# A change to a kernel

A Trainium2 kernel in raw Bass. Each change is traced through the code before it is run; then its result is given, and at the end why.

## The inputs

From the reference program:

~~~python
kernel_name = 'mk_adaln_d2_jaxref_r8_abd6d9'
~~~

The reference program's inputs, by name, type and shape:

~~~text
L0_attn_x: float32 [1, 1024, 256]
L0_attn_Wq: float32 [2048, 256]
L0_attn_Wk: float32 [512, 256]
L0_attn_Wv: float32 [512, 256]
L0_attn_Wo: float32 [256, 2048]
L0_attn_q_scale: float32 [128]
L0_attn_k_scale: float32 [128]
L0_ffn_w_gate: float32 [256, 64]
L0_ffn_w_shared_up: float32 [256, 128]
L0_ffn_w_shared_down: float32 [64, 256]
L0_ffn_w_up: float32 [64, 256, 64]
L0_ffn_w_down: float32 [64, 32, 256]
L0_c: float32 [1, 256]
L0_wmod: float32 [256, 1536]
L1_attn_log_A_diag: float32 [128]
L1_attn_B_mat: float32 [128, 256]
L1_attn_C_mat: float32 [256, 128]
L1_attn_D_vec: float32 [256]
L1_attn_ln_w: float32 [256]
L1_attn_ln_b: float32 [256]
L1_ffn_gate_weight: float32 [8, 256]
L1_ffn_gate_up_proj: float32 [8, 1024, 256]
L1_ffn_down_proj: float32 [8, 256, 512]
L1_c: float32 [1, 256]
L1_wmod: float32 [256, 1536]
~~~

## The kernel

This version passes the check below. Parts that the changes do not touch are left out, as marked.

~~~python
import concourse.bass as bass
from concourse import mybir
from contextlib import ExitStack
F32 = mybir.dt.float32
F32R = mybir.dt.float32r
BF16 = mybir.dt.bfloat16
I32 = mybir.dt.int32
U32 = mybir.dt.uint32
ALU = mybir.AluOpType
ACT = mybir.ActivationFunctionType
AX = mybir.AxisListType
P = 128
T, D = 1024, 256
NT = T // P
# ... lines 15 to 18 left out
E1, H1, TOPK1 = 8, 512, 2
EPT0 = P // H0
IT0 = E0 // EPT0
NSTATE = 128
QKV = HPG * HD + 2 * HD
PAIRS = TOPK1 * NT
SLOTS1 = P
NBE = 8
# ... lines 27 to 32 stand in the diff
NB1 = NBE + NBL
NXG = 6
NYO = 3
UNUSED = 4096
MASKED = -1e30
EPS_Q = 1e-6
EPS_LN = 1e-5
RSQRT_SEED = float(0x5F3759DF)
# ... lines 41 to 102 left out
def norm_part_at(n):
    for half in range(PHASES):
        s = n - (FIRST if half == 0 else PHASE * (half - 1))
        part = s - (5 if half % 2 or half == 0 else 8)
# ... lines 107 to 109 left out
def bank_plan():
    order, at, groups, needed, first_unit, whole_head = [], {}, 0, {}, {}, {}
    for n in range(FIRST, LAST):
        row = at.setdefault(n, [])
        def take(kind, index, detail=None):
            row.append((kind, index, detail, len(order)))
            order.append((kind, index))
        for k, u, j0, nb in prob_blocks_at(n):
            take("p", groups, (k, u, j0, nb))
# ... lines 119 to 124 left out
        for kind, index in projection_at(n):
# ... lines 126 to 147 left out
        if (m // HPG) % 2:
            free += [NP * m + 1, NP * m + 3]
        else:
            free.append(NP * m + 3)
    return base, free
# ... lines 153 to 159 stand in the diff
    def keep(name, shape, dt=F32):
        return ctx.enter_context(nc.sbuf_tensor(name, shape, dt))
    with ctx:
        x = keep("x", [P, NT, D])
        ident = keep("ident", [P, P])
# ... lines 165 to 169 left out
        iota128 = keep("iota128", [P, NB1])
        row_id = keep("row_id", [P, 1])
# ... lines 172 to 174 left out
        gates = keep("gates", [P, 4, D])
# ... lines 176 to 186 left out
        def stage(*specs):
            with ExitStack() as s:
                return [s.enter_context(nc.sbuf_tensor(name, shape, dt)) for name, shape, dt in specs]
        (hT_hi, hT_lo) = stage(("hT_hi", [P, KC, T], F32R), ("hT_lo", [P, KC, T], F32R))
        (xg, xgT, hidT, yo) = stage(
            ("xg", [P, NXG, D], F32), ("xgT", [P, 2, KC, SLOTS1], F32), ("hidT", [P, 2, H1 // P, SLOTS1], F32),
            ("yo", [P, NYO, D], F32))
        keep("under_hT", [P, 2 * KC * T])
        first_layer = ExitStack()
        def weights(name, shape, dt=F32):
            return first_layer.enter_context(nc.sbuf_tensor(name, shape, dt))
        wqkv_hi = weights("wqkv_hi", [P, KC, QKV], F32R)
        (wqkv_raw,) = stage(("wqkv_raw", [P, KC, QKV], F32))
        (wqkv_lo,) = stage(("wqkv_lo", [P, KC, QKV], F32R))
# ... lines 201 to 213 left out
        (wo_raw,) = stage(("wo_raw", [P, HPG, D], F32))
        (wo_lo,) = stage(("wo_lo", [P, HPG, D], F32R))
        weights("under_wo", [P, HPG, D])
        (v_hi, v_lo, prob, pT_hi, pT_lo, oT_hi, oT_lo, r_sb, o_f, mx, negb, rsum, rinv, rqs, gabs) = stage(
            ("v_hi", [P, 16, HD], F32R), ("v_lo", [P, 16, HD], F32R),
            ("prob", [P, 3, T], F32),
# ... lines 220 to 224 left out
        _, wmod, _, hT_a, _, xn_a, wmod1_t = stage(
            ("beside_v", [P, 16 * 256], F32), ("wmod", [P, KC, 6 * D], F32), ("beside_pT", [P, 16 * 256], F32),
            ("hT_a", [P, KC, T], F32), ("beside_pT_lo", [P, 16 * 256], F32), ("xn_a", [P, NT, D], F32),
            ("wmod1_t", [P, KC, 6 * D], F32))
        first_layer.close()
        HT = NT // 2
        xn_h = keep("xn_h", [P, HT, D])
        hT_h = keep("hT_h", [P, KC, 512])
        key = keep("key", [P, HT, E0])
        sig = keep("sig", [P, HT, E0])
        sel = keep("sel", [P, HT, E0])
        eq = keep("eq", [P, HT, E0])
        ws = keep("ws", [P, HT, E0])
        wc = keep("wc", [P, HT, E0])
# ... lines 239 to 244 left out
        wT = keep("wT", [E0, 512])
        w_sp, wbc, fa, _, _, _, fc, hid_hi, hid_lo = stage(
            ("w_sp", [P, NW, 2, 6 * P], F32R), ("wbc", [P, NC0, 512], F32), ("fa", [P, 2, 512], F32),
            ("beside_expert", [P, 2 * 256], F32), ("last_expert", [P, 8 * 256], F32), ("beside_fa", [P, 2, 512], F32),
            ("fc", [P, 2, 512], F32), ("hid_hi", [P, 2, 512], F32R), ("hid_lo", [P, 2, 512], F32R))
# ... lines 250 to 256 stand in the diff
            ("fill_top", [P, 8], F32), ("taken", [P, E1], F32),
            ("ends", [P, 4, E1], F32), ("count_i", [P, 2, E1], I32), ("pos_i", [P, 2, PAIRS], I32),
# ... lines 259 to 268 stand in the diff
        wgate1 = keep("wgate1", [P, KC, E1])
        bT = keep("bT", [P, KC, NSTATE])
        cT = keep("cT", [P, D])
        hs = keep("hs", [P, T])
# ... lines 273 to 283 left out
        ps = ctx.enter_context(nc.psum_tensor("ps", [P, 8, 512], F32))
        (setup_loaded, x_loaded, consts_ready, c_tanh, c_ready, mod_done, mod_ready, vec_step, ln_normed,
# ... lines 286 to 289 left out
         wo_scaled, y_added, kv_projected, key_sums, keys_copied, q_sums, r_spread, r_copied, o_normed) = [sem(n) for n in (
# ... lines 291 to 295 left out
            "wo_scaled y_added kv_projected key_sums keys_copied q_sums r_spread r_copied o_normed").split()]
        (gate_loaded, logits_done, logits_exp, shifted, sel_ready, counted, wc_ready,
         wc_transposed, wT_ready, wT_stored, w_ready, up_done, silu_done, gated, weighted,
         hid_hi_done, hid_lo_done, down_done, ssm_loaded, a_step, u_done, scanned, hc_done, z_ready,
         z_transposed, stored) = [sem(n) for n in (
            "gate_loaded logits_done logits_exp shifted sel_ready counted wc_ready "
            "wc_transposed wT_ready wT_stored w_ready up_done silu_done gated weighted "
            "hid_hi_done hid_lo_done down_done ssm_loaded a_step u_done scanned hc_done z_ready "
            "z_transposed stored").split()]
        w_raw_in = [sem(f"w_raw_in{b}") for b in range(NW)]
        wbc_in = [sem(f"wbc_in{b}") for b in range(NC0)]
# ... lines 307 to 319 stand in the diff
        rest_mod_loaded = sem("rest_mod_loaded")
        mod1_loaded = sem("mod1_loaded")
        mod_copied = sem("mod_copied")
        banks_marked = sem("banks_marked")
        x_in_sum = sem("x_in_sum")
        gate_up_done = sem("gate_up_done")
        places_ready = sem("places_ready")
        first_rows_stored = sem("first_rows_stored")
        c_loaded = sem("c_loaded")
        scales_loaded = sem("scales_loaded")
        x_rest_loaded = sem("x_rest_loaded")
        gates0_ready = sem("gates0_ready")
        cols_done = sem("cols_done")
        cols_copied = sem("cols_copied")
        sums_read = sem("sums_read")
        shift_ready = sem("shift_ready")
        rows_normed = sem("rows_normed")
        key_copied = sem("key_copied")
# ... lines 338 to 344 stand in the diff
            return range(4 * h, 4 * h + 4)
        block = ctx.enter_context(nc.Block())
        @block.sync
        def _(sp):
            sp.dma_start(ccol[:], c_d).then_inc(c_loaded, 16)
            sp.dma_start(wmod[:, :, 0:2 * D], wmod_d[:, 0, :, 0:2 * D]).then_inc(first_mod_loaded, 16)
            sp.dma_start(const[:], const_d).then_inc(setup_loaded, 16)
            sp.dma_start(wqkv_raw[:], w_attn_d[0]).then_inc(wqkv_raw_in, 16)
            sp.dma_start(qks[:], qk_scale_d).then_inc(scales_loaded, 16)
            sp.dma_start(wmod[:, :, 2 * D:], wmod_d[:, 0, :, 2 * D:]).then_inc(rest_mod_loaded, 16)
            sp.dma_start(wo_raw[:], w_out_d[0]).then_inc(wo_raw_in, 16)
            sp.dma_start(wmod1_t[:], wmod_d[:, 1, :, :]).then_inc(mod1_loaded, 16)
            for g in range(NG):
                if g < NG - 1:
                    sp.wait_ge(projected, g * NT + NT)
                    sp.dma_start(wqkv_raw[:], w_attn_d[g + 1]).then_inc(wqkv_raw_in, 16)
                if g > 0:
                    sp.wait_ge(wo_done, g * 4)
                    sp.dma_start(wo_raw[:], w_out_d[g]).then_inc(wo_raw_in, 16)
            def load_weights(u):
                if u >= NW:
                    sp.wait_ge(down_done, u - NW + 1)
                sp.dma_start(w_raw[:, u % NW, 1, :], ffn0_d[u % (1 + IT0)]).then_inc(w_raw_in[u % NW], 16)
            def load_gate_up(e):
                sp.dma_start(wgu[:, e, :], gate_up_d[:, e, :]).then_inc(w1_loaded, 16)
            rows0 = wt0_d.rearrange("(i e) t -> i e t", e=EPT0)
            combine_loads = [0]
            def load_combine(u):
# ... lines 373 to 375 left out
                if k >= NC0:
                    sp.wait_ge(weighted, weighted_by(k - NC0))
                sp.wait_ge(wT_stored, 16 * h + 16)
                sp.dma_start(wbc[:, k % NC0, :], rows0[i - 1][:, 512 * h:512 * h + 512].unsqueeze(1).to_broadcast(
                    [EPT0, H0, 512])).then_inc(wbc_in[k % NC0], 16)
            sp.wait_ge(scored, STEPS - PHASE)
            sp.wait_ge(square_sums, PHASES * 4)
            sp.wait_ge(key_sums, PHASES * 4)
            sp.dma_start(wgate[:], gate0_d).then_inc(gate_loaded, 16)
            for u in range(3):
                load_weights(u)
            sp.wait_ge(scored, STEPS)
            for u in range(3, 4):
                load_weights(u)
            sp.wait_ge(y_added, 4 * NG)
# ... lines 391 to 394 left out
            sp.dma_start(svec[:], ssm_vec_d).then_inc(ssm_loaded, 16)
            sp.dma_start(bT[:], bmat_d).then_inc(ssm_loaded, 16)
            sp.dma_start(cT[:], cmat_d).then_inc(ssm_loaded, 16)
            sp.dma_start(lnwb[:], lnwb_d.unsqueeze(0).to_broadcast([P, 2, D])).then_inc(ssm_loaded, 16)
            sp.dma_start(wgate1[:], gate1_d).then_inc(ssm_loaded, 16)
            for u in range(4, UNITS):
# ... lines 401 to 404 left out
                if 6 <= u < 6 + 3 * E1 and u % 3 == 0:
                    e = (u - 6) // 3
                    sp.dma_start(wdn[:, e, :, :], down1_d[:, e, :, :]).then_inc(w1_loaded, 16)
                if u == 28:
                    load_gate_up(7)
            for e in range(3):
                sp.wait_ge(down_done, UNITS - 4 + e)
                load_gate_up(e)
            sp.wait_ge(weighted, UNITS)
            load_gate_up(5)
            load_gate_up(6)
# ... lines 416 to 433 stand in the diff
            pool.wait_ge(one_ready, 1)
            def split(raw, hi, lo, raw_in, value, high, high_value, ready):
                pool.wait_ge(raw_in, value)
                nc.gpsimd.tensor_tensor(hi, raw, one[:].to_broadcast(list(raw.shape)) if len(raw.shape) == 2 else
                                        one[:].unsqueeze(2).to_broadcast(list(raw.shape)),
                                        ALU.mult).then_inc(high, 1)
                pool.wait_ge(high, high_value)
                nc.gpsimd.tensor_tensor(lo, raw, hi, ALU.subtract).then_inc(ready, 1)
            def outputs_low(m):
                pool.wait_ge(oT_hi_done, m + 1)
                nc.gpsimd.tensor_tensor(oT_lo[:, m % HPG, :], o_f[:], oT_hi[:, m % HPG, :],
                                        ALU.subtract).then_inc(oT_lo_done, 1)
            def normalise_keys(half):
                pool.wait_ge(keys_copied, 4 * half + 4)
                pool.wait_ge(qk_norm_step, half * NORM_STEPS + NORM_STEPS - 1)
                nc.gpsimd.tensor_tensor(k_f[:], k_f[:], rs_y[:, 16:20].unsqueeze(2).to_broadcast([P, 4, HD]),
                                        ALU.mult).then_inc(k_normed, 1)
            def output_weights(g):
                pool.wait_ge(gates0_ready, 1)
                pool.wait_ge(wo_raw_in, 16 * g + 16)
                nc.gpsimd.tensor_tensor(wo_raw[:], wo_raw[:], gates[:, 0:1, :].to_broadcast([P, HPG, D]),
                                        ALU.mult).then_inc(wo_scaled, 1)
                pool.wait_ge(wo_scaled, g + 1)
                split(wo_raw[:], wo_hi[:], wo_lo[:], wo_raw_in, 16 * g + 16, wo_high, g + 1, wo_ready)
            def scale_down(u):
                b = u % NW
                pool.wait_ge(w_raw_in[b], 16 * (u // NW) + 16)
                nc.gpsimd.tensor_tensor(w_raw[:, b, 1, 4 * P:], w_raw[:, b, 1, 4 * P:], gates[:, 1, :],
                                        ALU.mult).then_inc(w_scaled, 1)
            def weights_low(u):
                b = u % NW
                pool.wait_ge(w_high, u + 1)
                nc.gpsimd.tensor_tensor(w_sp[:, b, 1, :], w_raw[:, b, 1, :], w_sp[:, b, 0, :],
                                        ALU.subtract).then_inc(w_ready, 1)
            def shifted_rows(h):
                pool.wait_ge(gates1_ready, 2)
                pool.wait_ge(x_kept, 2 * h + 2)
                nc.gpsimd.tensor_tensor(x_b[:, 4 * h:4 * h + 4, :], x[:, 4 * h:4 * h + 4, :],
                                        lnwb[:, 1:2, :].to_broadcast([P, HT, D]), ALU.add).then_inc(x_shifted, 1)
            pool.wait_ge(wqkv_high, 1)
            for cols in (slice(HPG * HD, QKV), slice(0, HPG * HD)):
                nc.gpsimd.tensor_tensor(wqkv_lo[:, :, cols], wqkv_raw[:, :, cols], wqkv_hi[:, :, cols],
                                        ALU.subtract).then_inc(wqkv_ready, 1)
            normalise_keys(0)
            for g in range(NG):
# ... lines 479 to 483 left out
                if g < NG - 1:
                    split(wqkv_raw[:], wqkv_hi[:], wqkv_lo[:], wqkv_raw_in, 16 * g + 32, wqkv_high, g + 2, wqkv_ready)
# ... lines 486 to 508 left out
            def gather(b):
                if b >= NXG:
                    pool.wait_ge(xg_transposed, b - NXG + 1)
                nc.gpsimd.indirect_dma_start(
                    out=xg[:, b % NXG, :], out_offset=None, in_=first_rows1_d if b < NBE else rows1_d,
                    in_offset=bass.IndirectOffsetOnAxis(ap=token_i[:, b:b + 1], axis=0)
                ).then_inc(xg_in[b % NXG], 16)
            def scatter(b):
# ... lines 517 to 525 stand in the diff
            for b in range(NXG):
                if b == 3:
                    pool.wait_ge(ln_normed, NT + 2)
                    shifted_rows(1)
                gather(b)
            for b in range(NB1):
                scatter(b)
                if b == FIRST_LATE:
                    pool.wait_ge(slots_ready, 2)
                    pool.wait_ge(rows_stored, 32)
                    for c in range(NBE, b + NXG):
                        gather(c)
                if b + NXG < (NBE if b < FIRST_LATE else NB1):
                    gather(b + NXG)
        @block.scalar
        def _(act):
# ... lines 542 to 551 left out
            nc.scalar.activation(iota128[:], const[:, 3 * P:3 * P + NB1], ACT.Copy, scale=float(SLOTS1))
            nc.scalar.activation(row_id[:], const[:, 4 * P:4 * P + 1], ACT.Copy)
            nc.scalar.activation(iota[:], const[:, 3 * P:4 * P], ACT.Copy).then_inc(consts_ready, 1)
            def modulate_input(hf, kc):
                act.wait_ge(mod_ready, 1)
                b = 2 * hf + kc
                act.wait_ge(ln_transposed, b + 1)
                cols = hT_a[:, kc, hf * 512:hf * 512 + 512]
                nc.scalar.activation(cols, ps[:, INPUT_BANKS[hf][kc], :], ACT.Identity, bias=modc[:, 0, kc:kc + 1],
                                     scale=opc[:, 0, 2 + kc:3 + kc]).then_inc(h_full, 1)
                act.wait_ge(h_full, b + 1)
                nc.scalar.activation(hT_hi[:, kc, hf * 512:hf * 512 + 512], cols, ACT.Copy).then_inc(h_hi, 1)
# ... lines 564 to 571 left out
            rows1 = rows1_d.rearrange("(t p) d -> p t d", p=P)
            def store_rows(h, act_count):
# ... lines 574 to 579 left out
                act.dma_start(rows1[:, 4 * h:4 * h + 4, :], xn_r[:, 4 * h:4 * h + 4, :]).then_inc(rows_stored, 16)
# ... lines 581 to 589 left out
            def combine_out(h, bank):
# ... lines 591 to 595 left out
                act.dma_start(wt0_d[:, 512 * h:512 * h + 512], wT[:]).then_inc(wT_stored, 16)
# ... lines 597 to 615 left out
            def probs_high(index, detail, place):
                k, u, j0, nb = detail
# ... lines 618 to 784 left out
            for b in range(NB1 + 1):
                if b < NB1:
# ... lines 787 to 789 left out
                    nc.scalar.activation(fa1[:, b % 2, :], ps[:, GATE1, :], ACT.Silu).then_inc(fa1_done, 1)
# ... lines 791 to 803 left out
        def _(dve):
            steps = [0]
            def link(ins):
                steps[0] += 1
                ins.then_inc(vec_step, 1)
                dve.wait_ge(vec_step, steps[0])
# ... lines 810 to 846 left out
            def normalise(src, dst, tiles):
                for t in tiles:
                    nc.vector.tensor_scalar(dst[:, t % dst.shape[1], :], src(t), mv[:, t, 0:1], rs_y[:, LNC + t:LNC + t + 1],
                                            ALU.subtract, ALU.mult).then_inc(ln_normed, 1)
# ... lines 851 to 856 left out
            def input_low(count, src, kc, s):
                dve.wait_ge(h_hi, count)
                nc.vector.tensor_tensor(hT_lo[:, kc, s], src, hT_hi[:, kc, s], ALU.subtract).then_inc(h_lo, 1)
# ... lines 860 to 866 left out
            nc.vector.tensor_copy(csb[:], csil[:].unsqueeze(2).to_broadcast([P, 4, P])).then_inc(c_ready, 1)
# ... lines 868 to 878 left out
            nc.vector.tensor_scalar(opc[:, 0, 0:4], ps[:, 0, 0:4], 1.0, None, ALU.add).then_inc(mod_ready, 1)
# ... lines 880 to 887 left out
            nc.vector.tensor_scalar(opc[:, 0, 4:8], ps[:, 2, 0:4], 1.0, None, ALU.add).then_inc(cols_copied, 1)
# ... lines 889 to 922 left out
            def probs_low(index, detail, place):
                k, u, j0, nb = detail
# ... lines 925 to 928 left out
                nc.vector.tensor_tensor(pT_lo[dst],
                                        ps[:, ROTATING[place % 3], 0:nb * P].rearrange("p (j t) -> p j t", j=nb),
                                        pT_hi[dst], ALU.subtract).then_inc(pT_lo_done, 1)
            def keys_values(j, bank):
# ... lines 933 to 936 left out
                nc.vector.tensor_tensor(v_lo[:, j % 16, :], ps[:, bank, HD:2 * HD], v_hi[:, j % 16, :],
                                        ALU.subtract).then_inc(kv_copied, 1)
# ... lines 939 to 942 left out
            def queries_low(j, bank):
# ... lines 944 to 947 left out
                nc.vector.scalar_tensor_tensor(
                    qT_lo[c][:, :, t * P:(t + 1) * P], ps[:, bank, :].rearrange("p (h t) -> p h t", h=HPG),
                    qks[:, 0:1], qT_hi[c][:, :, t * P:(t + 1) * P], ALU.mult, ALU.subtract).then_inc(qT_lo_done, 1)
            def keys_low(half, bank):
                dve.wait_ge(kT_hi_done, half + 1)
                nc.vector.scalar_tensor_tensor(kT_lo[:, half % 3, :], ps[:, bank, :], qks[:, 1:2],
                                               kT_hi[:, half % 3, :], ALU.mult, ALU.subtract).then_inc(kT_lo_done, 1)
            def add_output(y, bank):
                dve.wait_ge(wo_done, y + 1)
                t0 = 2 * (y % 4)
                nc.vector.tensor_tensor(x[:, t0:t0 + 2, :], x[:, t0:t0 + 2, :],
                                        ps[:, bank, :].rearrange("p (r d) -> p r d", r=2), ALU.add).then_inc(y_added, 1)
# ... lines 960 to 970 left out
            def chosen_experts(h):
                last = top[:, 0:HT, TOPK0 - 1:TOPK0].to_broadcast([P, HT, E0])
# ... lines 973 to 995 left out
            for n in range(FIRST, LAST):
# ... lines 997 to 1057 left out
                if n == 0:
                    dve.wait_ge(cols_done, 2)
                    nc.vector.tensor_copy(modc[:, 1, :], ps[:, 3, 0:8])
                    nc.vector.tensor_scalar(opc[:, 1, :], ps[:, 3, 0:8], 1.0, None, ALU.add).then_inc(cols_copied, 1)
# ... lines 1062 to 1087 left out
            def gated_low(u):
                dve.wait_ge(hid_hi_done, u + 1)
                nc.vector.tensor_tensor(hid_lo[:, u % 2, :], fc[:, u % 2, :], hid_hi[:, u % 2, :],
                                        ALU.subtract).then_inc(hid_lo_done, 1)
# ... lines 1092 to 1102 left out
            def scan(h):
                dve.wait_ge(a_step, 2)
                dve.wait_ge(u_done, h + 1)
                nc.vector.tensor_tensor_scan(hs[:, h * 512:h * 512 + 512], a_disc[:].to_broadcast([P, 512]),
                                             ps[:, SUMS[h], :], 0.0 if h == 0 else hs[:, 511:512], ALU.mult,
                                             ALU.add).then_inc(scanned, 1)
                dve.wait_ge(scanned, h + 1)
            def state_rows(h):
                for mc in range(KC):
                    dve.wait_ge(hc_done, 2 * h + mc + 1)
                    nc.vector.scalar_tensor_tensor(zT[:, mc, :], hT_h[:, mc, :], opd[:, mc:mc + 1],
                                                   ps[:, SUMS[h] + 1 - mc, :], ALU.mult, ALU.add).then_inc(z_ready, 1)
            def state_stats(h):
                link(stats(sums_of(h), tiles_of(h), lambda t: dve.wait_ge(z_transposed, 2 * h + (t % 4) // 2 + 1)))
            def state_weighted(h):
                for t in tiles_of(h):
                    ins = nc.vector.scalar_tensor_tensor(xn_h[:, t % 4, :], sums_of(h)(t), mv[:, t, 0:1], lnwb[:, 0, :],
                                                         ALU.subtract, ALU.mult)
                link(ins)
            def state_added(h):
                dve.wait_ge(x_shifted, h + 1)
# ... lines 1124 to 1130 stand in the diff
                dve.wait_ge(logits_done, 3 + h)
                lg = ps[:, bank, 0:HT * E1].rearrange("p (t e) -> p t e", t=HT)
                link(nc.vector.reduce_max(rsm[:, 0, s], lg, AX.X))
                nc.vector.tensor_tensor(sig1[:, s, :], lg, rsm[:, 0, s].unsqueeze(2).to_broadcast(shape),
                                        ALU.subtract).then_inc(shifted, 1)
            def route(h):
                s = slice(4 * h, 4 * h + 4)
                shape = [P, HT, E1]
# ... lines 1139 to 1141 left out
                link(nc.vector.tensor_tensor(key1[:, s, :], key1[:, s, :],
                                             rsm[:, 1, s].unsqueeze(2).to_broadcast(shape), ALU.mult))
# ... lines 1144 to 1150 left out
                experts = iota[:, 0:E1].unsqueeze(1).to_broadcast(shape)
                for k in range(TOPK1):
                    ins = nc.vector.tensor_tensor(chosen[:, s, k, :], experts, topf[:, s, k:k + 1].to_broadcast(shape),
                                                  ALU.is_equal)
                link(ins)
                nc.vector.tensor_tensor(sel_b[:, s, 0:E1], chosen[:, s, 0, :], chosen[:, s, 1, :],
                                        ALU.add).then_inc(chosen_ready, 1)
                link(nc.vector.tensor_tensor(rsm[:, 2, s], top[:, s, 0], top[:, s, 1], ALU.add))
                link(nc.vector.reciprocal(rsm[:, 2, s], rsm[:, 2, s]))
                link(nc.vector.tensor_tensor(wpair[:, :, s], top[:, s, 0:TOPK1].rearrange("p t k -> p k t"),
                                             rsm[:, 2, s].unsqueeze(1).to_broadcast([P, TOPK1, HT]), ALU.mult))
            def earlier(i, tiles):
                return ps[:, ROUTE1[i], tiles[0] * E1:(tiles[-1] + 1) * E1].rearrange("p (t e) -> p t e", e=E1)
            def block_starts(sizes):
                link(nc.vector.tensor_tensor_scan(ends[:, 1, :], one[:].to_broadcast([P, E1]), sizes, 0.0, ALU.mult,
                                                  ALU.add))
                link(nc.vector.tensor_tensor(ends[:, 2, :], ends[:, 1, :], sizes, ALU.subtract))
            def early_blocks():
                dve.wait_ge(counted1, 1)
                total = ps[:, ROUTE1[0], NT * E1:(NT + 1) * E1]
# ... lines 1171 to 1187 left out
                shape = [P, HT, E1]
# ... lines 1189 to 1192 left out
            def late_blocks():
# ... lines 1194 to 1202 left out
                shape = [P, NT, E1]
                link(nc.vector.tensor_tensor(out1, earlier(1, tiles), taken[:].unsqueeze(1).to_broadcast(shape), ALU.is_lt))
                link(nc.vector.scalar_tensor_tensor(place1, out1, float(UNUSED), earlier(1, tiles), ALU.mult, ALU.add))
                link(nc.vector.tensor_tensor(place1, place1, ends[:, 2:3, :].to_broadcast(shape), ALU.add))
            def pair_places(nt):
                for k in range(TOPK1):
                    ins = nc.vector.tensor_tensor(placed[:, 0:nt, k, :], chosen[:, 0:nt, k, :], place1[:, 0:nt, :],
                                                  ALU.mult)
                link(ins)
                np_ = TOPK1 * nt
                link(nc.vector.reduce_sum(at_pair[:, 0:np_], placed[:, 0:nt, :, :].rearrange("p t k e -> p (t k) e"),
                                          AX.X))
                link(nc.vector.tensor_copy(pos_i[:, 0, 0:np_], at_pair[:, 0:np_]))
                link(nc.vector.tensor_scalar(pos_i[:, 1, 0:np_], pos_i[:, 0, 0:np_], SLOTS1 - 1, None,
                                             ALU.bitwise_and))
                link(nc.vector.tensor_copy(in_block[:, 0:np_], pos_i[:, 1, 0:np_]))
                link(nc.vector.tensor_tensor(block_at[:, 0:np_], at_pair[:, 0:np_], in_block[:, 0:np_], ALU.subtract))
            def pair_map(nt, nb):
                np_ = TOPK1 * nt
                link(nc.vector.tensor_tensor(block_eq[:, 0:np_, 0:nb],
                                             iota128[:, 0:nb].unsqueeze(1).to_broadcast([P, np_, nb]),
                                             block_at[:, 0:np_].unsqueeze(2).to_broadcast([P, np_, nb]), ALU.is_equal))
                nc.vector.tensor_scalar(block_hot[:, 0:np_, 0:nb], block_eq[:, 0:np_, 0:nb], row_id[:, 0:1], None,
                                        ALU.mult)
                for k in range(TOPK1):
                    pair_no = iota[:, 1 + k * NT:1 + k * NT + nt].unsqueeze(2).to_broadcast([P, nt, nb])
                    nc.vector.tensor_tensor(
                        block_hot[:, 0:np_, NBL:NBL + nb].rearrange("p (t k) n -> p t k n", k=TOPK1)[:, :, k, :],
                        block_eq[:, 0:np_, 0:nb].rearrange("p (t k) n -> p t k n", k=TOPK1)[:, :, k, :],
                        pair_no, ALU.mult)
                nc.vector.tensor_tensor(slot_hot[:, 0:np_, :], iota[:].unsqueeze(1).to_broadcast([P, np_, SLOTS1]),
                                        in_block[:, 0:np_].unsqueeze(2).to_broadcast([P, np_, SLOTS1]),
                                        ALU.is_equal).then_inc(map_ready, 1)
            def owners(nb, b0):
                link(nc.vector.tensor_tensor(block_end[:, 0:nb, :], ends[:, 1:2, :].to_broadcast([P, nb, E1]),
                                             iota128[:, 0:nb].unsqueeze(2).to_broadcast([P, nb, E1]), ALU.is_le))
                link(nc.vector.reduce_sum(owner[:, 0:nb], block_end[:, 0:nb, :], AX.X))
                nc.vector.tensor_scalar(owner_i[:, b0:b0 + nb], owner[:, 0:nb], float(E1 - 1), None,
                                        ALU.min).then_inc(owners_ready, 1)
            def slots(i, nb, b0):
                dve.wait_ge(mapped, i + 1)
                cd, hits = code[:, 0:nb], ps[:, ROUTE1[i], MAP_AT[i]:MAP_AT[i] + 2 * nb]
                link(nc.vector.tensor_copy(cd, hits[:, 0:nb]))
                link(nc.vector.scalar_tensor_tensor(cd, hits[:, nb:2 * nb], float(P), cd, ALU.mult, ALU.add))
# ... lines 1247 to 1255 stand in the diff
                    variances(tiles_of(1))
                    cubic_step(tiles_of(1))
                if u == 2:
                    newton_step(tiles_of(1))
                    shifts(tiles_of(1))
# ... lines 1261 to 1266 left out
                if u == 11:
                    expert_flags(1)
                if u == 12:
                    sigmoids(1)
                if u == 13:
# ... lines 1272 to 1277 stand in the diff
                    nc.vector.tensor_tensor(lnwb[:], lnwb[:], gates[:, 2:3, :].to_broadcast([P, 2, D]),
                                            ALU.mult).then_inc(gates1_ready, 1)
                if u == 18:
                    layer_out_stats(0)
                if u == 19:
# ... lines 1283 to 1309 left out
                if u == 33:
                    pair_places(HT)
# ... lines 1312 to 1315 left out
            def expert_hidden(b):
# ... lines 1317 to 1319 left out
                    dve.wait_ge(hid_transposed, b - 1)
                nc.vector.tensor_tensor(hid1[:, b % 2, :], fa1[:, b % 2, :], ps[:, VALUE1, :],
                                        ALU.mult).then_inc(hid1_done, 1)
            def expert_out(b):
# ... lines 1324 to 1331 stand in the diff
            variances(tiles_of(1))
            root_steps(tiles_of(1))
            shifts(tiles_of(1))
# ... lines 1335 to 1343 stand in the diff
            state_weighted(1)
            state_added(1)
            expert_hidden(1)
            expert_out(0)
# ... lines 1348 to 1362 left out
            pair_map(NT, NBL)
            expert_hidden(5)
            owners(NBL, NBE)
            expert_out(4)
            slots(1, NBL, NBE)
# ... lines 1368 to 1383 stand in the diff
                nc.tensor.matmul(out, w_hi_, m_hi, start=start, stop=False, skip_group_check=True)
                nc.tensor.matmul(out, w_hi_, m_lo, start=False, stop=False, skip_group_check=True)
                return nc.tensor.matmul(out, w_lo_, m_hi, start=False, stop=stop, skip_group_check=True)
            def transpose_input(hf):
                pe.wait_ge(ln_normed, 4 * hf + 4)
                for kc in range(KC):
                    for t in range(4):
                        ins = nc.tensor.transpose(ps[:, INPUT_BANKS[hf][kc], t * P:(t + 1) * P],
                                                  xn_a[:, 4 * hf + t, kc * P:(kc + 1) * P], ident[:])
                    ins.then_inc(ln_transposed, 1)
            def transpose_rows(rows, t0, kc, bank):
                for t in range(HT):
# ... lines 1396 to 1398 left out
            def mod_columns(w, layer, bank, col, kinds):
                for i, kind in enumerate(kinds):
                    for mc in range(KC):
                        j = col + KC * i + mc
                        for kc in range(KC):
                            ins = nc.tensor.matmul(ps[:, bank, j:j + 1],
                                                   w[kc][:, kind * D + mc * P:kind * D + (mc + 1) * P],
                                                   csil[:, 2 * layer + kc:2 * layer + kc + 1],
                                                   start=(kc == 0), stop=(kc == KC - 1), skip_group_check=True)
                return ins
            def gate_rows(w, layer, bank):
                for i, kind in enumerate((2, 5)):
                    for kc in range(KC):
                        ins = nc.tensor.matmul(ps[:, bank, i * D:(i + 1) * D], csb[:, 2 * layer + kc, :],
                                               w[kc][:, kind * D:(kind + 1) * D],
                                               start=(kc == 0), stop=(kc == KC - 1), skip_group_check=True)
# ... lines 1415 to 1454 left out
            def scores(n):
# ... lines 1456 to 1470 left out
                nc.tensor.matmul(ps[:, pair + c, kw - P:kw], ident_b[:], mask_b[:], start=False, stop=True,
                                 skip_group_check=True).then_inc(scored, 1)
            def transpose_probs(index, detail, place):
                k, u, j0, nb = detail
# ... lines 1475 to 1522 left out
            def mark_banks(h):
                for b in range(SUMS[h], SUMS[h] + 2):
                    for t in range(4):
                        ins = nc.tensor.matmul(ps[:, b, t * P:(t + 1) * P], ident_b[:], mask_b[:], start=(t == 0), stop=(t == 3),
                                               skip_group_check=True)
# ... lines 1528 to 1656 left out
            def count_pairs(h):
                pe.wait_ge(chosen_ready, h + 1)
                bank = ROUTE1[h]
                last = 4 * h + 3
# ... lines 1661 to 1712 left out
            def map_slots(i, nt, nb):
                pe.wait_ge(map_ready, i + 1)
                hits = ps[:, ROUTE1[i], MAP_AT[i]:MAP_AT[i] + 2 * nb].rearrange("p (a n) -> p a n", a=2)
                np_ = TOPK1 * nt
                for j in range(np_):
                    ins = nc.tensor.matmul(hits, slot_hot[:, j, :],
                                           block_hot[:, j, :].rearrange("p (a n) -> p a n", a=2)[:, :, 0:nb],
# ... lines 1720 to 1725 stand in the diff
            pe.wait_ge(x_kept, 4)
            both_rows(xn_h, 0, 1)
            def tokens(b):
                pe.wait_ge(xg_in[b % NXG], 16 * (b // NXG + 1))
                if b >= 1:
# ... lines 1731 to 1735 left out
            def half_up(b, e, v, bank, ready):
                for kc in range(KC):
                    c = kc * 2 * H1 + v * H1
                    ins = nc.tensor.matmul(ps[:, bank, :], xgT[:, b % 2, kc, :],
                                           wgu[:, bass.ds(e, 1), c:c + H1].rearrange("p a c -> p (a c)"),
                                           start=(kc == 0), stop=(kc == KC - 1))
                ins.then_inc(ready, 1)
            def hidden(b):
# ... lines 1744 to 1746 left out
                for c in range(H1 // P):
                    ins = nc.tensor.transpose(ps[:, HIDDEN1, c * P:(c + 1) * P], hid1[:, b % 2, c * P:(c + 1) * P], ident[:])
                ins.then_inc(hid_transposed, 1)
            def down1(b, e):
                pe.wait_ge(hidT_ready, b + 1)
                if b >= 1:
                    pe.wait_ge(y_ready, b)
                for c in range(H1 // P):
                    ins = nc.tensor.matmul(ps[:, DOWN1, 0:D], hidT[:, b % 2, c, :],
                                           wdn[:, bass.ds(e, 1), c, :].rearrange("p a d -> p (a d)"),
                                           start=(c == 0), stop=(c == H1 // P - 1))
# ... lines 1758 to 1763 stand in the diff
            for b in range(NB1 + 1):
                if b < NB1:
                    if b == NBE:
                        pe.wait_ge(owners_ready, 2)
                    e = pe.value_load(owner_i[0:1, b:b + 1], min_val=0, max_val=E1 - 1)
                    pe.wait_ge(xgT_ready, KC * (b + 1))
                    if b >= 1:
# ... lines 1771 to 1776 stand in the diff
                if b > 0:
                    hidden(b - 1)
                if b + 1 < NB1:
                    tokens(b + 1)
                if b == 4:
# ... lines 1782 to 1786 left out
                if b < NB1:
# ... lines 1788 to 1798 left out
def kernel(L0_attn_x, L0_attn_Wq, L0_attn_Wk, L0_attn_Wv, L0_attn_Wo, L0_attn_q_scale, L0_attn_k_scale,
# ... lines 1800 to 1810 left out
    for g in range(NG):
        rows = slice(g * HPG * HD, (g + 1) * HPG * HD)
        kv = slice(g * HD, (g + 1) * HD)
        cols = np.concatenate([a(L0_attn_Wq)[rows].T, a(L0_attn_Wk)[kv].T, a(L0_attn_Wv)[kv].T], axis=1)
        w_attn.append(k_on_partitions(cols))
        w_out.append(a(L0_attn_Wo)[:, rows].T.reshape(HPG, HD, D).transpose(1, 0, 2))
    def hidden_tile(gate, value, down):
        gv = np.stack([gate.reshape(KC, P, P), value.reshape(KC, P, P)], axis=1)
        return np.concatenate([gv.transpose(2, 0, 1, 3).reshape(P, 4 * P), down], axis=1)
    up = a(L0_ffn_w_shared_up)
    pad = np.zeros((D, P - HS), up.dtype)
    ffn0 = [hidden_tile(np.concatenate([up[:, HS:], pad], axis=1), np.concatenate([up[:, :HS], pad], axis=1),
                        np.concatenate([a(L0_ffn_w_shared_down), np.zeros((P - HS, D), up.dtype)], axis=0))]
# ... lines 1824 to 1827 left out
    gate_up = a(L1_ffn_gate_up_proj).transpose(0, 2, 1).reshape(E1, KC, P, 2 * H1).transpose(2, 0, 1, 3)
    down1 = a(L1_ffn_down_proj).transpose(0, 2, 1).reshape(E1, H1 // P, P, D).transpose(2, 0, 1, 3)
    n = np.arange(P)
    const = np.concatenate([np.eye(P), np.where(n[None, :] > n[:, None], MASKED, 0.0), n[:, None] < n[None, :],
                            np.broadcast_to(n, (P, P)), n[:, None]], axis=1).astype(np.float32)
    ins = {
        "x": a(L0_attn_x).reshape(T, D),
        "w_attn": np.stack(w_attn), "w_out": np.stack(w_out),
        "qk_scale": np.stack([a(L0_attn_q_scale), a(L0_attn_k_scale)], axis=1),
        "gate0": k_on_partitions(a(L0_ffn_w_gate)), "ffn0": np.stack(ffn0),
        "c": np.concatenate([a(L0_c).reshape(KC, P).T, a(L1_c).reshape(KC, P).T], axis=1),
        "wmod": np.stack([k_on_partitions(a(L0_wmod)), k_on_partitions(a(L1_wmod))], axis=1),
        "const": const,
        "ssm_vec": np.concatenate([a(L1_attn_log_A_diag)[:, None], a(L1_attn_D_vec).reshape(KC, P).T], axis=1),
        "bmat": k_on_partitions(a(L1_attn_B_mat).T), "cmat": a(L1_attn_C_mat).T,
        "lnwb": np.stack([a(L1_attn_ln_w), a(L1_attn_ln_b)]),
        "gate1": k_on_partitions(a(L1_ffn_gate_weight).T), "gate_up1": gate_up.reshape(P, E1, KC * 2 * H1),
        "down1": down1,
    }
    ins = {k: np.ascontiguousarray(v) for k, v in ins.items()}
    nc = bacc.Bacc("TRN2", target_bir_lowering=False, num_devices=1)
    aps = [nc.dram_tensor("in_" + k, v.shape, F32, kind="ExternalInput").ap() for k, v in ins.items()]
    out = nc.dram_tensor("out", (T, D), F32, kind="ExternalOutput").ap()
# ... lines 1851 to 1857 stand in the diff
~~~

## The check

Each version is built for the chip and then run in the instruction-level simulator with its race detector on. The run must end, and the outputs must be finite and agree with the reference within bounds. A version can fail by a data race, a semaphore race, a deadlock, NaN or inf, wrong values, a read of memory that it has not written, or a refusal by the build. The simulator fills memory that was never written with NaN and refuses most reads of bytes that still belong to an earlier tile.

## Change 1, to the kernel above

~~~diff
--- before.py
+++ after.py
@@ -27,6 +27,7 @@
 LEFT_OVER = 256
 FIRST_LATE = 4
 MAP_AT = (128, 256)
+WEIGHTS_AT = (320, 352)
 TOKENS1, HIDDEN1, DOWN1, GATE1, VALUE1 = 0, 1, 2, 4, 5
 ROUTE1 = (1, 3)
 NBL = (T // 2 * TOPK1 + LEFT_OVER + E1 * (SLOTS1 - 1)) // SLOTS1
@@ -153,7 +154,7 @@
 UNIT_BASE, UNIT_FREE = unit_plan()
 NORM_STEPS = 3 + 3 * NEWTON
 def program(nc, x_d, w_attn_d, w_out_d, qk_scale_d, gate0_d, ffn0_d, c_d, wmod_d, const_d,
-            ssm_vec_d, bmat_d, cmat_d, lnwb_d, gate1_d, gate_up_d, down1_d, out_d, wt0_d, rows1_d, first_rows1_d, pairs1_d):
+            ssm_vec_d, bmat_d, cmat_d, lnwb_d, gate1_d, gate_up_d, down1_d, out_d, wt0_d, rows1_d, first_rows1_d, sums1_d):
     ctx = ExitStack()
     def sem(name):
         return ctx.enter_context(nc.semaphore(name))
@@ -250,7 +251,8 @@
         (w_raw,) = stage(("w_raw", [P, NW, 2, 6 * P], F32))
         (wgu, chosen, placed, at_pair, fill, fill_key, picked, fill_top, taken,
          ends, count_i, pos_i, in_block, block_at, block_end, owner, code, token_f, empty, token_i, pair_i, owner_i,
-         wpair, fa1, hid1, _, slot_hot, block_hot, block_eq) = stage(
+         wpair, wslot, spare_row, fa1, hid1, _, slot_hot, block_hot, block_eq,
+         pw_top, pw_rest, block_w) = stage(
             ("wgu", [P, E1, KC * 2 * H1], F32),
             ("chosen", [P, NT, TOPK1, E1], F32), ("placed", [P, NT, TOPK1, E1], F32), ("at_pair", [P, PAIRS], F32),
             ("fill", [P, E1, 4], F32), ("fill_key", [P, E1, 4], F32), ("picked", [P, E1, 4], F32),
@@ -259,10 +261,11 @@
             ("in_block", [P, PAIRS], F32), ("block_at", [P, PAIRS], F32), ("block_end", [P, NBL, E1], F32),
             ("owner", [P, NBL], F32), ("code", [P, NBL], F32), ("token_f", [P, NBL], I32), ("empty", [P, NBL], F32),
             ("token_i", [P, NB1], I32), ("pair_i", [P, NB1], I32), ("owner_i", [P, NB1], I32),
-            ("wpair", [P, TOPK1, NT], F32), ("fa1", [P, 2, H1], F32), ("hid1", [P, 2, H1], F32),
-            ("beside_hid_lo", [P, 5 * 256], F32), ("slot_hot", [P, PAIRS, SLOTS1], BF16), ("block_hot", [P, PAIRS, 2 * NBL], BF16),
-            ("block_eq", [P, PAIRS, NBL], F32))
-        y_pair = stage(("y_first", [P, NT, D], F32), ("y_second", [P, NT, D], F32))
+            ("wpair", [P, TOPK1, NT], F32), ("wslot", [P, NB1], F32),
+            ("spare_row", [P, 2], F32), ("fa1", [P, 2, H1], F32), ("hid1", [P, 2, H1], F32),
+            ("beside_hid_lo", [P, 1208 - NB1 - 2], F32), ("slot_hot", [P, PAIRS, SLOTS1], BF16), ("block_hot", [P, PAIRS, 2 * NBL], BF16),
+            ("block_eq", [P, PAIRS, NBL], F32), ("pw_top", [P, NT, TOPK1], BF16), ("pw_rest", [P, 2, NT, TOPK1], F32),
+            ("block_w", [P, PAIRS, 3, NBL], BF16))
         keep("under_layers", [P, 88 * 256])
         xn_r = keep("xn_r", [P, NT, D])
         wdn = keep("wdn", [P, E1, H1 // P, D])
@@ -307,13 +310,14 @@
         w_high = sem("w_high")
         xg_in = [sem(f"xg_in{b}") for b in range(NXG)]
         yo_out = [sem(f"yo_out{b}") for b in range(NYO)]
-        y_in = [sem(f"y_in{b}") for b in range(4)]
+        x_final, x_in_sums, weights_spread, weights_mapped, weights_copied = [sem(n) for n in (
+            "x_final x_in_sums weights_spread weights_mapped weights_copied").split()]
         (w1_loaded, rows_stored, chosen_ready, counted1, map_ready, mapped, slots_ready, owners_ready, xg_transposed,
          xgT_ready, gate_done, value_done, fa1_done, hid1_done, hid_transposed, hidT_ready, expert_done,
-         y_ready, y_summed) = [sem(n) for n in (
+         y_ready) = [sem(n) for n in (
             "w1_loaded rows_stored chosen_ready counted1 map_ready mapped slots_ready owners_ready xg_transposed "
             "xgT_ready gate_done value_done fa1_done hid1_done hid_transposed hidT_ready expert_done "
-            "y_ready y_summed").split()]
+            "y_ready").split()]
         w_scaled = sem("w_scaled")
         one_ready = sem("one_ready")
         first_mod_loaded = sem("first_mod_loaded")
@@ -338,7 +342,6 @@
         x_kept = sem("x_kept")
         gates1_ready = sem("gates1_ready")
         x_shifted = sem("x_shifted")
-        x_out = sem("x_out")
         def weighted_by(k):
             return 2 + k if k < IT0 else 3 + k
         def tiles_of(h):
@@ -416,18 +419,16 @@
             sp.wait_ge(down_done, UNITS)
             load_gate_up(3)
             load_gate_up(4)
+            sums1_rows = sums1_d[0:T, :].rearrange("(t p) d -> p t d", p=P)
+            for h in range(2):
+                sp.wait_ge(x_final, h + 1)
+                sp.dma_start(sums1_rows[:, 4 * h:4 * h + 4, :], x[:, 4 * h:4 * h + 4, :]).then_inc(x_in_sums, 16)
+            sp.dma_start(sums1_d[T:T + SLOTS1, :], x[:, 0, :]).then_inc(x_in_sums, 16)
             for b in range(NYO):
                 sp.wait_ge(yo_out[b], 16 * len(range(b, NB1, NYO)))
-            pairs1 = pairs1_d.rearrange("(k t p) d -> k p t d", k=TOPK1, p=P)
-            for hf in range(2):
-                for k in range(TOPK1):
-                    sp.dma_start(y_pair[k][:, 4 * hf:4 * hf + 4, :],
-                                 pairs1[k, :, 4 * hf:4 * hf + 4, :]).then_inc(y_in[2 * hf + k], 16)
-            out_rows = out_d.rearrange("(t p) d -> p t d", p=P)
-            for hf in range(2):
-                sp.wait_ge(x_out, hf + 1)
-                sp.dma_start(out_rows[:, 4 * hf:4 * hf + 4, :], x[:, 4 * hf:4 * hf + 4, :]).then_inc(stored, 16)
-            sp.wait_ge(stored, 32)
+            sp.dma_start(out_d.rearrange("(p t) d -> p (t d)", p=P),
+                         sums1_d[0:T, :].rearrange("(p t) d -> p (t d)", p=P)).then_inc(stored, 16)
+            sp.wait_ge(stored, 16)
         @block.gpsimd
         def _(pool):
             nc.gpsimd.memset(one[:], 1.0).then_inc(one_ready, 1)
@@ -517,9 +518,13 @@
                 pool.wait_ge(y_ready, b + 1)
                 if b in (0, NBE):
                     pool.wait_ge(places_ready, 1 if b == 0 else 2)
+                if b == 0:
+                    pool.wait_ge(x_in_sums, 48)
+                else:
+                    pool.wait_ge(yo_out[(b - 1) % NYO], 16 * ((b - 1) // NYO + 1))
                 nc.gpsimd.indirect_dma_start(
-                    out=pairs1_d, out_offset=bass.IndirectOffsetOnAxis(ap=pair_i[:, b:b + 1], axis=0),
-                    in_=yo[:, b % NYO, :], in_offset=None, bounds_check=TOPK1 * T - 1, oob_is_err=False
+                    out=sums1_d, out_offset=bass.IndirectOffsetOnAxis(ap=pair_i[:, b:b + 1], axis=0),
+                    in_=yo[:, b % NYO, :], in_offset=None, compute_op=ALU.add
                 ).then_inc(yo_out[b % NYO], 16)
             pool.wait_ge(slots_ready, 1)
             pool.wait_ge(first_rows_stored, 16)
@@ -1124,7 +1129,8 @@
                 for t in tiles_of(h):
                     ins = nc.vector.scalar_tensor_tensor(x[:, t, :], xn_h[:, t % 4, :], rs_y[:, LNC + t:LNC + t + 1], x_b[:, t, :],
                                                          ALU.mult, ALU.add)
-                link(ins)
+                ins.then_inc(x_final, 1)
+                dve.wait_ge(x_final, h + 1)
             def route_shift(h, bank):
                 s = slice(4 * h, 4 * h + 4)
                 shape = [P, HT, E1]
@@ -1247,9 +1253,30 @@
                 link(nc.vector.tensor_scalar(token_f[:, 0:nb], cd, float(T - P), None, ALU.add))
                 nc.vector.tensor_scalar(token_i[:, b0:b0 + nb], token_f[:, 0:nb], (T // 2 if i == 0 else T) - 1, None,
                                         ALU.bitwise_and).then_inc(slots_ready, 1)
-                link(nc.vector.tensor_scalar(empty[:, 0:nb], cd, 0.0, float(UNUSED), ALU.is_equal, ALU.mult))
-                nc.vector.scalar_tensor_tensor(pair_i[:, b0:b0 + nb], cd, -float(P), empty[:, 0:nb], ALU.add,
-                                               ALU.add).then_inc(places_ready, 1)
+                dve.wait_ge(slots_ready, i + 1)
+                link(nc.vector.tensor_scalar(empty[:, 0:nb], cd, 0.0, spare_row[:, i:i + 1], ALU.is_equal, ALU.mult))
+                link(nc.vector.tensor_copy(cd, token_i[:, b0:b0 + nb]))
+                nc.vector.tensor_tensor(pair_i[:, b0:b0 + nb], cd, empty[:, 0:nb], ALU.add).then_inc(places_ready, 1)
+            def spread_weights(nt, nb):
+                pair_w = wpair[:, :, 0:nt].rearrange("p k t -> p t k")
+                top_part, rest, last = pw_top[:, 0:nt, :], pw_rest[:, 0, 0:nt, :], pw_rest[:, 1, 0:nt, :]
+                link(nc.vector.tensor_copy(top_part, pair_w))
+                link(nc.vector.tensor_tensor(rest, pair_w, top_part, ALU.subtract))
+                link(nc.vector.tensor_copy(top_part, rest))
+                link(nc.vector.tensor_tensor(last, rest, top_part, ALU.subtract))
+                shape = [P, nt, TOPK1, nb]
+                for part, w in enumerate((pair_w, rest, last)):
+                    ins = nc.vector.tensor_tensor(
+                        block_w[:, 0:TOPK1 * nt, part, 0:nb].rearrange("p (t k) n -> p t k n", k=TOPK1),
+                        block_eq[:, 0:TOPK1 * nt, 0:nb].rearrange("p (t k) n -> p t k n", k=TOPK1),
+                        w.unsqueeze(3).to_broadcast(shape), ALU.mult)
+                ins.then_inc(weights_spread, 1)
+            def slot_weights(i, nb, b0):
+                dve.wait_ge(weights_mapped, i + 1)
+                ws_, parts = wslot[:, b0:b0 + nb], ps[:, ROUTE1[i], WEIGHTS_AT[i]:WEIGHTS_AT[i] + 3 * nb]
+                link(nc.vector.tensor_copy(ws_, parts[:, 0:nb]))
+                link(nc.vector.tensor_tensor(ws_, parts[:, nb:2 * nb], ws_, ALU.add))
+                link(nc.vector.tensor_tensor(ws_, parts[:, 2 * nb:3 * nb], ws_, ALU.add))
             for u in range(UNITS):
                 gate(u)
                 if u == 1:
@@ -1272,6 +1299,10 @@
                     expert_weights(1)
                 if u == 14:
                     capped_weights(1, SUMS[1] + 1)
+                if u == 15:
+                    for i, size in enumerate((T // 2, T)):
+                        nc.vector.tensor_scalar(spare_row[:, i:i + 1], row_id[:], float(T - ((T - P) & (size - 1))), None,
+                                                ALU.add)
                 if u == 16:
                     dve.wait_ge(ssm_loaded, 80)
                     nc.vector.tensor_scalar(opd[:], svec[:, 1:1 + KC], 1.0, None, ALU.add)
@@ -1324,8 +1355,8 @@
                 dve.wait_ge(expert_done, b + 1)
                 if b >= NYO:
                     dve.wait_ge(yo_out[b % NYO], 16 * (b // NYO))
-                nc.vector.tensor_tensor(yo[:, b % NYO, :], ps[:, DOWN1, 0:D], gates[:, 3, :],
-                                        ALU.mult).then_inc(y_ready, 1)
+                nc.vector.scalar_tensor_tensor(yo[:, b % NYO, :], ps[:, DOWN1, 0:D], wslot[:, b:b + 1],
+                                               gates[:, 3, :], ALU.mult, ALU.mult).then_inc(y_ready, 1)
             pair_map(HT, NBE)
             layer_out_stats(1)
             slots(0, NBE, 0)
@@ -1335,9 +1366,11 @@
             dve.wait_ge(x_kept, 3)
             normalise(xt, xn_h, (4, 5))
             owners(NBE, 0)
+            spread_weights(HT, NBE)
             scan(1)
             state_rows(1)
             expert_hidden(0)
+            slot_weights(0, NBE, 0)
             state_stats(1)
             variances(tiles_of(1))
             root_steps(tiles_of(1))
@@ -1368,16 +1401,11 @@
             for b in range(6, NB1):
                 expert_hidden(b)
                 expert_out(b - 1)
+                if b == 6:
+                    spread_weights(NT, NBL)
+                if b == 7:
+                    slot_weights(1, NBL, NBE)
             expert_out(NB1 - 1)
-            for hf in range(2):
-                for k in range(TOPK1):
-                    dve.wait_ge(y_in[2 * hf + k], 16)
-                    if k:
-                        dve.wait_ge(y_summed, hf + 1)
-                    for t in range(4 * hf, 4 * hf + 4):
-                        ins = nc.vector.scalar_tensor_tensor(x[:, t, :], y_pair[k][:, t, :], wpair[:, k, t:t + 1],
-                                                             x[:, t, :], ALU.mult, ALU.add)
-                    ins.then_inc(x_out if k else y_summed, 1)
         @block.tensor
         def _(pe):
             def three(out, w_hi_, w_lo_, m_hi, m_lo, start, stop):
@@ -1720,6 +1748,13 @@
                                            start=(j == 0),
                                            stop=(j == np_ - 1), skip_group_check=True)
                 ins.then_inc(mapped, 1)
+            def map_weights(i, nt, nb):
+                pe.wait_ge(weights_spread, i + 1)
+                sums = ps[:, ROUTE1[i], WEIGHTS_AT[i]:WEIGHTS_AT[i] + 3 * nb].rearrange("p (a n) -> p a n", a=3)
+                for j in range(TOPK1 * nt):
+                    ins = nc.tensor.matmul(sums, slot_hot[:, j, :], block_w[:, j, :, 0:nb], start=(j == 0),
+                                           stop=(j == TOPK1 * nt - 1), skip_group_check=True)
+                ins.then_inc(weights_mapped, 1)
             map_slots(0, HT, NBE)
             pe.wait_ge(rows_normed, 18)
             pe.wait_ge(ln_normed, NT + 2)
@@ -1758,6 +1793,7 @@
                 ins.then_inc(expert_done, 1)
             tokens(0)
             state_in(1)
+            map_weights(0, HT, NBE)
             pe.wait_ge(owners_ready, 1)
             pe.wait_ge(w1_loaded, 16 * 2 * E1)
             before = None
@@ -1771,6 +1807,8 @@
                         pe.wait_ge(fa1_done, b)
                     if b == 6:
                         map_slots(1, NT, NBL)
+                    if b == 8:
+                        map_weights(1, NT, NBL)
                     half_up(b, e, 0, GATE1, gate_done)
                 if b == 0:
                     state_out(1)
@@ -1851,7 +1889,7 @@
     wt0 = nc.dram_tensor("combine0", (E0, T), F32, kind="Internal").ap()
     rows1 = nc.dram_tensor("rows1", (T, D), F32, kind="Internal").ap()
     first_rows1 = nc.dram_tensor("first_rows1", (T // 2, D), F32, kind="Internal").ap()
-    pairs1 = nc.dram_tensor("pairs1", (TOPK1 * T, D), F32, kind="Internal").ap()
-    program(nc, *aps, out, wt0, rows1, first_rows1, pairs1)
+    sums1 = nc.dram_tensor("sums1", (T + SLOTS1, D), F32, kind="Internal").ap()
+    program(nc, *aps, out, wt0, rows1, first_rows1, sums1)
     r = run_bass_kernel_spmd(nc, [{"in_" + k: v for k, v in ins.items()}], core_ids=[0])
     return r.results[0]["out"].reshape(1, T, D)
~~~

### Trace

1. Hunks in order.
 - `WEIGHTS_AT = (320, 352)` names new PSUM columns.
 - `pairs1_d` becomes `sums1_d`, with T+128 rows.
 - The overlay stage gains `wslot`, `spare_row`, `pw_top`, `pw_rest` and `block_w`. The pad shrinks from 1280 to 1208-NB1-2 words, and `y_pair` goes.
 - Semaphores: `y_in`, `y_summed` and `x_out` go; `x_final`, `x_in_sums`, `weights_spread`, `weights_mapped` and `weights_copied` arrive.
 - SP stores x into `sums1`, fills the spare rows and copies to `out` at the end.
 - `scatter` becomes a chained accumulate.
 - `state_added` increments `x_final`.
 - `slots` builds the row index; `spread_weights`, `slot_weights` and the u == 15 `spare_row` write are new.
 - `expert_out` scales by `wslot`; the final DVE sum goes.
 - PE gains `map_weights`, called after `state_in(1)` and at b == 8.

2. Constants. NBL = (1024+256+1016)//128 = 17 and NB1 = 25. The weight columns are 320..343 in bank 1 (3*8) and 352..402 in bank 3 (3*17). The map columns are 128..143 and 256..289. Nothing overlaps, and all columns are below 512.

3. Space under `under_layers`, 88*256 = 22528 words.
 - `wgu` is 16384; the small tensors through `block_at` are 496; `block_end` is 136; four NBL tensors are 68; three NB1 tensors are 75; `wpair` is 16; `wslot` and `spare_row` are 27.
 - `fa1` and `hid1` are 2048, the pad 1181, `slot_hot` 1024, `block_hot` 272, `block_eq` 272, `pw_top` 8, `pw_rest` 32, `block_w` 408.
 - The sum is 22447 words, or 89788 of 90112 bytes. Rounding each tensor to 32 bytes would add 28+28+6+3 = 65 words, giving 22512. It still stays below `xn_r`.

4. Does the early `spare_row` write at u == 15 hit a live layer-0 tensor? It lies near word 17200. The `w_sp` stage depends on NW and NC0, which are left out, so the exact neighbour cannot be fixed here. The pad names suggest a gap there; no fault is shown.

5. Row indices. A pair's code is p + 128(1+8k+t), and an empty slot's is 0. Adding 896 and masking with 511 or 1023 gives p+128t for a real slot, and 384 or 896 for an empty one. `spare_row` is p+1024-384 or p+1024-896, so an empty slot lands on row 1024+p, within T+128. A block belongs to one expert and a token names an expert once, so indices are unique within one DMA. The Trainium skill demands that uniqueness for an accumulating scatter, and here it holds.

6. Are the accumulates ordered against each other? Scatter b waits `yo_out[(b - 1) % NYO]` at `16 * ((b - 1) // NYO + 1)`: b=1 waits yo_out[0] ≥ 16, b=4 waits yo_out[0] ≥ 32, b=24 waits yo_out[2] ≥ 128. These are full counts with no later increment in flight on that semaphore. Scatter 0 waits `x_in_sums` at 48, all three stores. The final copy waits all 25 scatters. Ordered.

7. Weight split. Part 0 rounds `pair_w` to bf16 on its write, part 1 rounds `rest`, and part 2 rounds `last`. The one-hot products sum back to the fp32 weight. Links separate each dependent pair. `slot_hot` and `block_eq` still hold the i=0 map when `spread_weights(HT, NBE)` runs, and the i=1 map at b == 6.

8. Deadlock at the second map? DVE at b=7 runs `expert_hidden(7)`, `expert_out(6)`, then waits `weights_mapped` ≥ 2. PE reaches `map_weights(1)` at b=8 after `fa1_done` ≥ 8, before `hidden(7)`. What PE needs up to there comes from earlier DVE work: `down1(6)` waits y_ready ≥ 6, met by `expert_out(5)`. `wslot[8]` is first read in `expert_out(8)`, in iteration 9. No cycle.

9. Bank 1 after the first map. `ROUTE1 = (1, 3)` and `HIDDEN1` is 1, so the i=0 weights sit in the bank that `hidden` writes: `nc.tensor.transpose(ps[:, HIDDEN1, c * P:(c + 1) * P], ...)` covers columns 0..511, and c=2 covers 256..383, which contains 320..343. Does anything hold `hidden(0)` until `slot_weights(0, NBE, 0)` has read them?

10. DVE order is `state_rows(1)`, `expert_hidden(0)`, `slot_weights(0, NBE, 0)`, `state_stats(1)`. `expert_hidden(0)` increments `hid1_done` to 1 before the three bank-1 reads begin. Those reads signal only `vec_step`, through `link`, which is the DVE's own wait. `weights_copied` is created, yet no printed line increments it or waits on it.

11. PE side. At b=0: gate half, `state_out(1)`, `tokens(1)`, then the rest of block 0. At b=1: `value_load`, `xgT_ready` ≥ 4, `fa1_done` ≥ 1, gate half, then `hidden(0)`. The loop from its head to `hidden(b - 1)` is fully printed and has no other wait. `fa1_done` ≥ 1 comes before `expert_hidden(0)`, which uses `fa1`. `state_out(1)` feeds on `scan(1)`, also earlier on DVE.

12. The three opening lines of `hidden` are left out. They can wait on `hid1_done` and on an earlier `hidT_ready`, but they are unchanged, and the change gives no semaphore saying the weights were copied. A wait on `hid1_done` ≥ 2 there would be circular, since block 1's value half comes after `hidden(0)`. The producer of `xgT_ready` is unseen too; no printed DVE line between `slot_weights(0)` and `expert_hidden(1)` increments it, so it carries no evident order.

13. Before the change this was safe: the last bank-1 reader on DVE was `slots(0, NBE, 0)`, ahead of `expert_hidden(0)`, so `hid1_done` covered it. The new read stands after that increment. With `hid1_done` at 1, PE transposes into bank 1 while DVE makes three dependent reads of it. The Trainium skill states that a TensorE write with a VectorE read on one bank and quadrant is a collision that the hardware does not arbitrate.

14. Bank 3 for i=1: the printed loop's banks are 0, 1, 2, 4 and 5, so columns 352..402 are not overwritten by it. `scalar_tensor_tensor` in `expert_out` has one PSUM input, a [P,1] SBUF scalar and one SBUF tensor, which is legal.

15. Weighing. The indices, scatter chain, space and second map hold. The unordered pair is `hidden(0)` writing bank 1 against `slot_weights(0)` reading it, present on every schedule with no edge in the printed lines. Wrong weights could follow, but the race detector should report the pair first. A data race is expected.

Verdict before the run: it fails with a data race (chance of passing: 11 in 100).

### Result

The version failed with a data race.

~~~text
PsumBankConflict: PSUM bank conflict (core 0): PE WRITE(ps) and the earlier DVE READ(ps) both use PSUM bank 1, partitions 0-31, and nothing orders them: the earlier instruction is DVE instruction #1163 and engine PE is only synchronized with DVE instructions through #1162.
Prior Instruction I-5453 : DVE TensorCopy wait:S[weights_mapped]>=1 out=[dt.float32@wslot_set:[[25, 128], [1, 8]]] in=[dt.float32@ps_set+832:[[4096, 128], [1, 8]]]  update:S[vec_step]++1
Current Instruction I-11017 :  PE Matmult wait:S[hid1_done]>=1 out=[dt.float32@ps_set+512:[[4096, 128], [1, 128]]] in=[dt.float32@ident_set:[[128, 128], [1, 128]], dt.float32@hid1_set:[[1024, 128], [1, 128]]] start_tensor_calc=True stop_tensor_calc=True is_transpose=True tile_size=(128, 128) tile_position=(0, 0) 
~~~

## Trying a fix

Steps 9 to 13 found this. DVE instruction #1163 is the first `tensor_copy` of `slot_weights(0, NBE, 0)`, reading bank 1; the PE transpose in `hidden(0)`, holding only `hid1_done` at 1, is synchronised through #1162. `weights_copied` must cover the last read.

~~~diff
--- before.py
+++ after.py
@@ -1277,5 +1277,6 @@
                 link(nc.vector.tensor_copy(ws_, parts[:, 0:nb]))
                 link(nc.vector.tensor_tensor(ws_, parts[:, nb:2 * nb], ws_, ALU.add))
-                link(nc.vector.tensor_tensor(ws_, parts[:, 2 * nb:3 * nb], ws_, ALU.add))
+                nc.vector.tensor_tensor(ws_, parts[:, 2 * nb:3 * nb], ws_, ALU.add).then_inc(weights_copied, 1)
+                dve.wait_ge(weights_copied, i + 1)
             for u in range(UNITS):
                 gate(u)
@@ -1813,4 +1814,6 @@
                 if b == 0:
                     state_out(1)
+                if b == 1:
+                    pe.wait_ge(weights_copied, 1)
                 if b > 0:
                     hidden(b - 1)
~~~

The last bank-1 read now signals `weights_copied`, and PE waits for it before `hidden(0)`. DVE gets there from `map_weights(0, HT, NBE)` and block 0's value half, both earlier on PE, so no cycle appears. The second increment follows DVE's own wait for the first. Bank 3 needs no such wait, since no printed later write reaches it. What remains is a fault in left-out lines or in the accumulated values that the first stop hid. Chance of passing: 86 in 100.

The patched version passed the check.

The pass confirms that the new order closes the pair and brings no deadlock; the patched version was not run on a chip. The patch cures the fault and keeps the change whole. It gives up the overlap of `hidden(0)` with the three weight reads. The same order could be had on DVE, by finishing those reads before `hid1_done` rises. The forecast's place for block 0's value half rests on left-out lines.

## Why change 1 failed

The rule that decides the case is the one in the message, which the Trainium skill also states per bank and quadrant: two engines may not use one PSUM bank on the same partitions unless something orders them.

In the first kernel no weight read of bank 1 stood after the `hid1_done` increment, and that version passes the check.

A chip would be harmed if the accesses overlap: it raises PSUM_COLLISION, and the read can return wrong data.

The trace in hindsight. Steps 9 to 11 and 13 decided it, and the message confirms the pair.

The recounts agree: NBL 17, NB1 25, 22447 words (89788 bytes), 22512 with rounding, columns 320..343 and 352..402, scatter waits 16, 32 and 128. Step 14 is false in part: its list of the loop's banks leaves out bank 3, which `map_slots(1, NT, NBL)` writes at b == 6 and `map_weights(1, NT, NBL)` at b == 8. Its conclusion is not harmed by that: the map columns are 256..289, and that write is issued first.

Step 12 rested on the unprinted opening of `hidden`; the message shows its wait is `hid1_done`>=1. Step 13's "last bank-1 reader" rests on the unprinted `SUMS`, and step 14's conclusion on the left-out lines of the loop; those that run only at b == 4 come before the weights of i=1 are written at b == 8.

The patched version's pass settles, in the simulator only, the doubt in step 4 and the scatter, map and space checks of steps 3 and 5 to 8. The trace named no second fault, and the run showed none.

To carry over. When a change adds a PSUM read that shares a bank and quadrant with a later TensorE write, check that the read is covered by some increment on which that write waits; disjoint columns and a wait on the reader's own engine do not order the two.
